# A change to a kernel

A Trainium2 kernel in raw Bass. Each change is traced through the code before it is run; then its result is given, and at the end why.

## The inputs

From the reference program:

~~~python
kernel_name = 'mk_adj_resnorm_d4_adj_r2_9ef161'
~~~

The reference program's inputs, by name, type and shape:

~~~text
x: float32 [64, 128, 384]
adj: float32 [64, 128, 128]
L0_gnn_W_left: float32 [384, 384]
L0_gnn_b_left: float32 [384]
L0_gnn_W_self: float32 [384, 384]
L0_gnn_b_self: float32 [384]
L0_gnn_W_right: float32 [384, 384]
L0_gnn_b_right: float32 [384]
L0_gnn_gamma: float32 [384]
L0_gnn_beta: float32 [384]
L1_gnn_Wq: float32 [384, 384]
L1_gnn_Wk: float32 [384, 384]
L1_gnn_Wv: float32 [384, 384]
L1_gnn_bv: float32 [384]
L1_gnn_Wo: float32 [384, 384]
L1_gnn_bo: float32 [384]
L2_gnn_W_left: float32 [2, 384, 384]
L2_gnn_W_right: float32 [2, 384, 384]
L2_gnn_W_lin: float32 [2, 384, 384]
L2_gnn_b_lin: float32 [2, 384]
L2_gnn_ln_a: float32 [2, 384]
L2_gnn_ln_b: float32 [2, 384]
L3_gnn_Wl: float32 [2, 384, 384]
L3_gnn_bl: float32 [2, 384]
L3_gnn_Ws: float32 [2, 384, 384]
L3_gnn_bs: float32 [2, 384]
L3_gnn_Wr: float32 [2, 384, 384]
L3_gnn_br: float32 [2, 384]
L3_gnn_ln_w: float32 [2, 384]
L3_gnn_ln_b: float32 [2, 384]
~~~

## The kernel

This version passes the check below. Parts that the changes do not touch are left out, as marked.

~~~python
import concourse.bass as bass
from concourse import mybir
from contextlib import ExitStack
G, N, D = 64, 128, 384
KT = D // 128
U = 4
HEADS, HEAD = 12, 32
HV = HEAD + 1
NB = 13
LO_ROW = 32
NG = 11
fp32 = mybir.dt.float32
# ... lines 13 to 19 left out
def is_live(K, c):
    return not isinstance(K, int) or 0 <= 2 * K + c < G
def steps(eng, body, tail, head=1):
    for c in range(-head, 2 * U):
        body(0, c)
    with eng.Fori(U, LAST - U // 2 + 1, U // 2) as K:
        for c in range(U):
            body(K, c)
    for c in range(U + tail):
        body(LAST, c)
# ... lines 30 to 32 left out
        core = Core(nc, ctx, x_in, adj_in, w_in, bias_in, gain_in)
        digcn(core, 0, x_in, x_in, scratch[0], bias=0, gain=0, closing=True)
        attention(core, 1, scratch[0], scratch[1])
        exp_gnn(core, 2, scratch[1], None, scratch[2], gain=2, bias=5)
        exp_gnn(core, 3, scratch[2], scratch[1], scratch[3], gain=4, bias=6)
        digcn(core, 4, scratch[3], None, scratch[4], bias=7, gain=6, closing=False)
        digcn(core, 5, scratch[4], scratch[3], out, bias=10, gain=8, closing=True)
WEIGHTS = [(0, 3), (3, 4), (7, 3), (10, 3), (13, 3), (16, 3)]
class Core:
    def __init__(self, nc, ctx, x_in, adj_in, w_in, bias_in, gain_in):
        self.nc, self.ctx, self.sems, self.phases_with = nc, ctx, {}, {}
        self.adj_in, self.w_in, self.bias_in, self.gain_in = adj_in, w_in, bias_in, gain_in
        self.ident = self.sb("ident", [128, 128])
# ... lines 46 to 55 left out
        self.banks = [ctx.enter_context(nc.psum_tensor(f"bank{i}", [128, 512], fp32)) for i in range(8)]
    def scalar(self, k):
        return self.scalars[:, k:k + 1]
    def sb(self, name, shape, dt=fp32):
        return self.ctx.enter_context(self.nc.sbuf_tensor(name, shape, dt))
# ... lines 61 to 74 left out
    def split_hi(self, act, n, m):
        act.wait_ge(self.sem(f"w_loaded{m}"), 16 * self.uses(n, m))
        act.activation(self.w_hi[:, n % 2, m], self.w_raw[:, m], ACT.Copy).then_inc(self.sem(f"w_hi{m}"), 1)
    def split_lo(self, pool, n, m):
        pool.wait_ge(self.sem(f"w_hi{m}"), self.uses(n, m))
        pool.tensor_tensor(self.w_lo[:, n % 2, m], self.w_raw[:, m],
                           self.w_hi[:, n % 2, m].bitcast(fp32), ALU.subtract).then_inc(self.sem(f"w_lo{m}"), 1)
# ... lines 82 to 84 left out
FIRST, OTHERS = slice(0, 3), slice(3, NB)
def bias_hi(core, act, raw, rows):
    act.wait_ge(core.sem("bias_clear"), 1 if rows is FIRST else 2)
    for p in (0, LO_ROW):
        act.activation(core.bias[p:p + 1, rows], raw[p:p + 1, rows], ACT.Copy).then_inc(core.sem("bias_hi"), 1)
def bias_lo(core, dve, raw, rows):
    dve.wait_ge(core.sem("bias_hi"), 2 if rows is FIRST else 4)
    p = slice(LO_ROW, LO_ROW + 1)
    dve.tensor_tensor(core.bias[p, rows], raw[p, rows], core.bias[p, rows].bitcast(fp32), ALU.subtract)\
# ... lines 94 to 98 left out
def setup_gpsimd(core, pool):
    s = core.sem
    for t in (core.ident, core.upper, core.lower, core.lowtri):
        pool.memset(t[:, :], 0.0 if t is core.ident else 1.0).then_inc(s("consts"), 1)
    pool.wait_ge(s("consts"), 4)
    for t, op, fill in ((core.ident, ALU.not_equal, 1.0), (core.lowtri, ALU.is_ge, 0.0), (core.lower, ALU.is_gt, 0.0)):
# ... lines 105 to 116 left out
def setup_vector(core, dve, raw):
    for rows in (FIRST, OTHERS):
        dve.memset(core.bias[:, rows].bitcast(fp32), 0.0).then_inc(core.sem("bias_clear"), 1)
# ... lines 120 to 123 left out
class Phase:
    def __init__(self, core, n):
        self.core, self.n, self.used = core, n, set()
# ... lines 127 to 134 left out
    def upto(self, name, K, c, per=1, extra=0):
        if isinstance(K, int):
            c = min(c, G - 1 - 2 * K)
        count = K * (2 * per) + (self.base(name) + c + 1) * per + extra
        return max(count, 0) if isinstance(K, int) else count
    def pairs(self, name, K, c, per=1, extra=0):
        if isinstance(K, int):
            c = min(c, G - 1 - 2 * K)
        count = K * per + (self.base(name) // 2 + c // 2 + 1) * per + extra
        return max(count, 0) if isinstance(K, int) else count
    def moved(self, name, K, c, slots, per):
        count = K * (2 * per // slots) + (self.base(f"{name}{c % slots}") // slots + c // slots + 1) * per
        return max(count, 0) if isinstance(K, int) else count
def mm3(pe, out, lhs, rhs, first, last):
    pe.matmul(out, lhs[0], rhs[0], start=first, stop=False)
    pe.matmul(out, lhs[0], rhs[1], start=False, stop=False)
    return pe.matmul(out, lhs[1], rhs[0], start=False, stop=last)
def tile_of(dram, K, c):
# ... lines 153 to 158 stand in the diff
    S, T, B = ph.sem, ph.upto, ph.moved
    temper = float(D) ** -0.5
    wh, wl = core.w_hi[:, n % 2], core.w_lo[:, n % 2]
    bT, bS, bL, bR, bH, bE, bC = (core.banks[i] for i in range(7))
    with ExitStack() as lc:
        sb = lambda name, shape, dt=fp32: lc.enter_context(nc.sbuf_tensor(f"{name}_{n}", shape, dt))
# ... lines 165 to 167 left out
        xT = [sb(f"xT{i}", [128, 2, KT, N], fp32r) for i in "hl"]
        xT32 = sb("xT32", [128, 2, KT, N])
# ... lines 170 to 183 left out
        MX, NM, ES, DS, RS, RI, DG = range(7)
# ... lines 185 to 188 left out
        with nc.Block() as block:
            @block.sync
            def _(sp):
                if n == 0:
                    setup_sync(core, sp, bias_raw)
                result, event = (o, "o") if closing else (y, "y")
                def body(K, c):
                    if is_live(K, c - 4):
# ... lines 197 to 205 stand in the diff
                        sp.dma_start(adj[:, sl], tile_of(core.adj_in, K, c + 2)).then_inc(S(f"adjacency{sl}"), 16)
                    if isinstance(K, int) and K == 0 and c == 0:
                        if n == 0:
                            sp.dma_start(core.gain[:, :, :], core.gain_in.unsqueeze(0).to_broadcast([128, NG, D]))\
                                .then_inc(core.sem("gain_loaded"), 16)
                        if n + 1 < len(WEIGHTS):
                            core.load_weights(sp, n + 1)
                    if closing and is_live(K, c + 1):
                        sp.wait_ge(S("y"), T("y", K, c + 1 - U))
                        sl = (c + 1) % U
                        sp.dma_start(res[:, sl], tile_of(res_src, K, c + 1)).then_inc(S(f"residual{sl}"), 16)
                steps(sp, body, 4, head=3)
# ... lines 218 to 220 left out
            def _(pe):
                pe.wait_ge(core.sem("consts"), 8 + len(SCALARS))
                def project(K, bank, m, c):
# ... lines 224 to 228 left out
                    for kt in range(KT):
                        last = mm3(pe, bank[:, 0:D], [v[:, c % 2, kt] for v in xT],
                                   [wh[:, m, kt], wl[:, m, kt]], False, kt == KT - 1)
                    return last
                def body(K, c):
                    if is_live(K, c):
                        pe.wait_ge(S("xT32"), T("xT32", K, c))
                        pe.wait_ge(S("exp"), T("exp", K, c - 1))
                        for kt in range(KT):
                            last = pe.matmul(bS[:, 0:N], xT32[:, c % 2, kt], xT32[:, c % 2, kt],
                                             start=kt == 0, stop=kt == KT - 1)
                        last.then_inc(S("scores"), 1)
                        pe.wait_ge(S("xT_lo"), T("xT_lo", K, c))
                        pe.wait_ge(S("hL_lo"), T("hL_lo", K, c - 1))
                        project(K, bL, 0, c).then_inc(S("hL_ps"), 1)
                    if is_live(K, c - 1):
                        pe.wait_ge(S("delta"), T("delta", K, c - 1))
                        pe.wait_ge(S("eT"), T("eT", K, c - 2))
                        pe.transpose(bE[:, 0:N], delta[:, (c - 1) % 2], core.ident[:, :]).then_inc(S("eT_ps"), 1)
# ... lines 248 to 261 stand in the diff
                    if is_live(K, c - 1):
                        pe.wait_ge(S("eT_lo"), T("eT_lo", K, c - 1))
                        pe.wait_ge(S("hL_lo"), T("hL_lo", K, c - 1))
                        pe.wait_ge(S("hR_lo"), T("hR_lo", K, c - 1))
                        pe.wait_ge(S("z"), T("z", K, c - 2))
                        mm3(pe, bC[:, 0:D], [v[:, 0] for v in eTs], [v[:, (c - 1) % 2] for v in hL], True, False)
                        mm3(pe, bC[:, 0:D], [v[:, 1] for v in eTs], [v[:, (c - 1) % 2] for v in hR], False, True)\
                            .then_inc(S("ctx"), 1)
                steps(pe, body, 1)
            @block.scalar
            def _(act):
                if n == 0:
                    setup_scalar(core, act, bias_raw)
                def body(K, c):
# ... lines 276 to 278 left out
                    if is_live(K, c):
# ... lines 280 to 283 left out
                        act.activation(hL[0][:, c % 2], bL[:, 0:D], ACT.Copy).then_inc(S("hL_hi"), 1)
                    if is_live(K, c - 2):
                        act.wait_ge(S("nmr"), T("nmr", K, c - 2))
                        act.activation(t[:, (c - 2) % 2], z[:, (c - 2) % 2], ACT.Identity, bias=col(c - 2, NMR),
                                       scale=col(c - 2, RSTD)).then_inc(S("t"), 1)
                    if is_live(K, c - 1):
                        act.wait_ge(S("eT"), T("eT", K, c - 1))
                        act.activation(eTs[0][:, :, :], eT[:, :, :], ACT.Copy).then_inc(S("eT_hi"), 1)
                    if is_live(K, c):
# ... lines 293 to 301 stand in the diff
                        act.activation(o[:, (c - 3) % 2], y[:, (c - 3) % 2], ACT.Identity, bias=col(c - 3, NMR2),
                                       scale=col(c - 3, RSTD2)).then_inc(S("o"), 1)
                    if is_live(K, c):
                        act.wait_ge(S("self_ps"), T("self_ps", K, c))
                        act.wait_ge(S("diag"), T("diag", K, c))
                        act.wait_ge(S("z"), T("z", K, c - 2))
                        act.activation(selfp[:, c % 2], bH[:, 0:D], ACT.Copy, scale=col(c, DG)).then_inc(S("self"), 1)
                steps(act, body, 3)
            @block.gpsimd
            def _(pool):
                if n == 0:
                    setup_gpsimd(core, pool)
                def body(K, c):
# ... lines 315 to 320 left out
                    if is_live(K, c - 3) and closing:
                        pool.wait_ge(S("agg2"), T("agg2", K, c - 3))
                        pool.tensor_tensor(col(c - 3, VE2), col(c - 3, AG2 + 1), core.scalar(EPS_OUTER), ALU.add).then_inc(S("veps2"), 1)
                        pool.wait_ge(S("veps2"), T("veps2", K, c - 3))
                        pool.tensor_tensor(col(c - 3, RSTD2), col(c - 3, VE2), core.scalar(INV_SQRT), ALU.pow).then_inc(S("rstd2"), 1)
                    if is_live(K, c - 1):
# ... lines 327 to 332 stand in the diff
                        tt = t[:, (c - 2) % 2]
                        pool.tensor_tensor(tt, tt, core.gain[:, gain], ALU.mult).then_inc(S("gained"), 1)
                        pool.wait_ge(S("gained"), T("gained", K, c - 2))
                        pool.tensor_tensor(tt, tt, core.gain[:, gain + 1], ALU.add).then_inc(S("shifted"), 1)
                steps(pool, body, 3)
            @block.vector
            def _(dve):
                if n == 0:
                    setup_vector(core, dve, bias_raw)
                def body(K, c):
# ... lines 343 to 349 left out
                    if is_live(K, c):
                        dve.wait_ge(S("scores"), T("scores", K, c))
# ... lines 352 to 362 left out
                    if is_live(K, c - 3):
                        dve.wait_ge(S("shifted"), T("shifted", K, c - 3))
                        if closing:
                            dve.wait_ge(S(f"residual{(c - 3) % U}"), B("residual", K, c - 3, U, 16))
                            dve.scalar_tensor_tensor(y[:, (c - 3) % 2], t[:, (c - 3) % 2], 0.0, res[:, (c - 3) % U],
                                                     op0=ALU.max, op1=ALU.add).then_inc(S("y"), 1)
                        else:
                            dve.wait_ge(S(f"stored{(c - 5) % 2}"), B("stored", K, c - 5, 2, 16))
                            dve.tensor_scalar(y[:, (c - 3) % 2], t[:, (c - 3) % 2], 0.0, None, ALU.max).then_inc(S("y"), 1)
                    if is_live(K, c):
                        dve.wait_ge(S("exp"), T("exp", K, c))
                        dve.wait_ge(S(f"adjacency{c % U}"), B("adjacency", K, c, U, 16))
# ... lines 375 to 395 left out
                    if is_live(K, c):
                        dve.wait_ge(S("hL_hi"), T("hL_hi", K, c))
                        dve.tensor_tensor(hL[1][:, c % 2], bL[:, 0:D], hL[0][:, c % 2].bitcast(fp32),
                                          ALU.subtract).then_inc(S("hL_lo"), 1)
# ... lines 400 to 404 left out
                    if is_live(K, c):
                        dve.wait_ge(S("rinv"), T("rinv", K, c))
                        dve.tensor_tensor_reduce(out=dscr[:, :], in0=delta[:, c % 2], in1=core.ident[:, :],
                                                 scale=col(c, RI), scalar=0.0, op0=ALU.mult, op1=ALU.add,
                                                 accum_out=col(c, DG)).then_inc(S("diag"), 1)
                    if is_live(K, c - 3) and closing:
                        dve.wait_ge(S("rstd2"), T("rstd2", K, c - 3))
                        dve.scalar_tensor_tensor(col(c - 3, NMR2), col(c - 3, AG2), -1.0, col(c - 3, RSTD2), op0=ALU.mult,
                                                 op1=ALU.mult).then_inc(S("nmr2"), 1)
                    if is_live(K, c):
# ... lines 415 to 425 stand in the diff
    ph = Phase(core, n)
    S, T, P2, B = ph.sem, ph.upto, ph.pairs, ph.moved
    temper = float(D) ** -0.5
    wh, wl = core.w_hi[:, n % 2], core.w_lo[:, n % 2]
    bG, (bT, bH, bU, bA, bC) = core.banks[0:3], core.banks[3:8]
    GP = 2 * KT
    with ExitStack() as lc:
        sb = lambda name, shape, dt=fp32: lc.enter_context(nc.sbuf_tensor(f"{name}_{n}", shape, dt))
        x = sb("x", [128, U, D])
# ... lines 435 to 440 stand in the diff
        mask = sb("mask", [128, 2, 2, N])
        w = sb("w", [128, 2, N])
        u = sb("u", [128, N])
        e = sb("e", [128, N])
        ea = sb("ea", [128, N])
        eTs = [sb(f"eT{i}", [128, 2, N], fp32r) for i in "hl"]
# ... lines 447 to 454 left out
        def xT_of(c):
            return [v[:, c // 2 % 2, :, c % 2] for v in xT]
        def tiles(bank):
            return bank[:, 0:D].rearrange("p (a b) -> p a b", a=KT)
        def chunk(v, j):
            return v[:, 2 * j:2 * j + 2].rearrange("p a b c -> p (a b c)")
        with nc.Block() as block:
            @block.sync
            def _(sp):
                if n + 1 < len(WEIGHTS):
                    core.load_weights(sp, n + 1)
                result, event = (o, "o") if closing else (y, "y")
                def body(K, c):
                    if is_live(K, c - 4):
# ... lines 469 to 477 stand in the diff
                        sl = (c + 3) % U
                        sp.dma_start(adj[:, sl], tile_of(core.adj_in, K, c + 3)).then_inc(S(f"adjacency{sl}"), 16)
                    if closing and is_live(K, c + 1):
                        sp.wait_ge(S("y"), T("y", K, c + 1 - U))
                        sl = (c + 1) % U
                        sp.dma_start(res[:, sl], tile_of(res_src, K, c + 1)).then_inc(S(f"residual{sl}"), 16)
                steps(sp, body, 4, head=4)
# ... lines 485 to 487 left out
            def _(pe):
# ... lines 489 to 491 left out
                def pair_product(K, c, j):
                    pe.wait_ge(S("g_lo"), P2("g_lo", K, c - 2, per=KT, extra=j - 2))
                    for k in (2 * j, 2 * j + 1):
                        cols = slice(k % KT * 128, (k % KT + 1) * 128)
                        for kt in range(KT):
                            last = mm3(pe, bG[j][:, k % 2 * 2 * N:(k % 2 + 1) * 2 * N],
                                       [wh[:, k // KT, kt, cols], wl[:, k // KT, kt, cols]],
                                       [v[:, c // 2 % 2, kt].rearrange("p a b -> p (a b)") for v in xT],
                                       kt == 0, kt == KT - 1)
                    last.then_inc(S("g_ps"), 1)
                def body(K, c):
                    if c % 2 == 0 and is_live(K, c):
                        pe.wait_ge(S("xT_lo"), T("xT_lo", K, c + 1))
# ... lines 505 to 516 left out
                    if is_live(K, c):
                        xh, xl = xT_of(c)
                        pe.wait_ge(S("h_lo"), T("h_lo", K, c - 1))
                        pe.matmul(bH[:, 0:D], core.ones[:, :], core.bias[:, bias], start=True, stop=False)
                        for kt in range(KT):
                            last = mm3(pe, bH[:, 0:D], [xh[:, kt], xl[:, kt]], [wh[:, 2, kt], wl[:, 2, kt]],
                                       False, kt == KT - 1)
                        last.then_inc(S("h_ps"), 1)
                        pe.wait_ge(S("g_lo"), P2("g_lo", K, c, per=KT))
                        pe.wait_ge(S("w"), T("w", K, c - 1))
                        for kt in range(KT):
                            last = mm3(pe, bU[:, 0:2 * N].rearrange("p (a b) -> p a b", a=2), [xh[:, kt], xl[:, kt]],
                                       [v[:, kt::KT, c % 2] for v in g], kt == 0, kt == KT - 1)
                        last.then_inc(S("u_ps"), 1)
                    if is_live(K, c + 1):
# ... lines 532 to 544 stand in the diff
                def g_hi(K, c, j):
                    if is_live(K, c):
                        act.wait_ge(S("g_ps"), P2("g_ps", K, c, per=KT, extra=j - 2))
                        act.activation(chunk(g[0], j), bG[j][:, :], ACT.Copy).then_inc(S("g_hi"), 1)
                def h_hi(K, c):
                    if is_live(K, c):
                        act.wait_ge(S("h_ps"), T("h_ps", K, c))
                        act.activation(h[0][:, c % 2, 0:D], bH[:, 0:D], ACT.Copy).then_inc(S("h_hi"), 1)
                def body(K, c):
# ... lines 554 to 561 left out
                    if is_live(K, c - 1):
                        act.wait_ge(S("ea"), T("ea", K, c - 1))
                        act.activation(eTs[0][:, (c - 1) % 2], ea[:, :], ACT.Copy).then_inc(S("eT_hi"), 1)
# ... lines 565 to 567 left out
                    if is_live(K, c - 2):
                        act.wait_ge(S("nq"), T("nq", K, c - 2))
                        act.activation(t[:, c % 2], bC[:, 0:D], ACT.Identity, bias=col(c, NQ), scale=col(c, Q))\
                            .then_inc(S("t"), 1)
                    if c % 2 == 1:
                        h_hi(K, c)
                    if is_live(K, c + 1):
# ... lines 575 to 582 stand in the diff
                        act.activation(o[:, (c - 3) % 2], y[:, (c - 3) % 2], ACT.Identity, bias=col(c - 3, NMR2),
                                       scale=col(c - 3, RSTD2)).then_inc(S("o"), 1)
                steps(act, body, 3, head=3)
            @block.gpsimd
            def _(pool):
                def body(K, c):
                    core.next_split(pool, core.split_lo, n, K, c)
                    if is_live(K, c):
                        pool.wait_ge(S(f"adjacency{c % U}"), B("adjacency", K, c, U, 16))
                        pool.wait_ge(S("w"), T("w", K, c - 2))
                        pool.tensor_tensor(mask[:, c % 2, 1], adj[:, c % U], core.upper[:, :], ALU.mult).then_inc(S("mask_r"), 1)
                        pool.wait_ge(S("adjT"), T("adjT", K, c))
                        pool.tensor_tensor(mask[:, c % 2, 0], adjT[:, c % 2], core.lowtri[:, :], ALU.mult).then_inc(S("mask_l"), 1)
                    if is_live(K, c - 2):
                        pool.wait_ge(S("agg"), T("agg", K, c - 2))
# ... lines 598 to 603 stand in the diff
                    if is_live(K, c - 3) and closing:
                        pool.wait_ge(S("agg2"), T("agg2", K, c - 3))
                        pool.tensor_tensor(col(c - 3, VE2), col(c - 3, AG2 + 1), core.scalar(EPS_OUTER), ALU.add).then_inc(S("veps2"), 1)
                        pool.wait_ge(S("veps2"), T("veps2", K, c - 3))
                        pool.tensor_tensor(col(c - 3, RSTD2), col(c - 3, VE2), core.scalar(INV_SQRT), ALU.pow).then_inc(S("rstd2"), 1)
                    if is_live(K, c - 2):
                        pool.wait_ge(S("t"), T("t", K, c - 2))
                        tt = t[:, c % 2]
# ... lines 612 to 618 stand in the diff
                def masked(K, c):
                    if is_live(K, c - 1):
                        dve.wait_ge(S("exp"), T("exp", K, c - 1))
                        dve.wait_ge(S("adjT"), T("adjT", K, c - 1))
                        dve.wait_ge(S("eT_lo"), T("eT_lo", K, c - 2))
                        dve.tensor_tensor(ea[:, :], e[:, :], adjT[:, (c - 1) % 2], ALU.mult).then_inc(S("ea"), 1)
                def ctx_stats(K, c):
# ... lines 626 to 633 left out
                def g_lo(K, c, j):
                    dve.wait_ge(S("g_hi"), P2("g_hi", K, c, per=KT, extra=j - 2))
                    dve.tensor_tensor(chunk(g[1], j), bG[j][:, :], chunk(g[0], j).bitcast(fp32),
                                      ALU.subtract).then_inc(S("g_lo"), 1)
                def body(K, c):
                    if is_live(K, c - 1):
                        dve.wait_ge(S("u_ps"), T("u_ps", K, c - 1))
# ... lines 641 to 651 left out
                    if is_live(K, c - 3):
                        dve.wait_ge(S("shifted"), T("shifted", K, c - 3))
                        if closing:
                            dve.wait_ge(S(f"residual{(c - 3) % U}"), B("residual", K, c - 3, U, 16))
                            dve.scalar_tensor_tensor(y[:, (c - 3) % 2], t[:, (c - 3) % 2], 0.0, res[:, (c - 3) % U],
                                                     op0=ALU.max, op1=ALU.add).then_inc(S("y"), 1)
                        else:
                            dve.wait_ge(S(f"stored{(c - 5) % 2}"), B("stored", K, c - 5, 2, 16))
# ... lines 660 to 689 left out
                    if is_live(K, c):
                        dve.wait_ge(S("h_hi"), T("h_hi", K, c))
                        dve.tensor_tensor(h[1][:, c % 2, 0:D], bH[:, 0:D], h[0][:, c % 2, 0:D].bitcast(fp32),
                                          ALU.subtract).then_inc(S("h_lo"), 1)
                    if is_live(K, c - 3) and closing:
                        dve.wait_ge(S("rstd2"), T("rstd2", K, c - 3))
# ... lines 696 to 704 stand in the diff
    ph = Phase(core, n)
    S, T, B = ph.sem, ph.upto, ph.moved
    scale = float(D) ** -0.5
    R = 128 // HEAD
    wh, wl = core.w_hi[:, n % 2], core.w_lo[:, n % 2]
    banks = core.banks
    eT_banks = banks[4:7]
    bOT, bV, bT, bY = banks[4:8]
    with ExitStack() as lc:
        sb = lambda name, shape, dt=fp32: lc.enter_context(nc.sbuf_tensor(f"{name}_{n}", shape, dt))
        x = sb("x", [128, U, D])
# ... lines 716 to 721 stand in the diff
        e = sb("e", [128, 2, HEADS, N])
        eT = sb("eT", [128, HEADS, N])
        half = sb("half", [128, HEADS, N // 2])
        quarter = sb("quarter", [128, HEADS, N // 4])
        oT = [sb(f"oT{i}", [128, KT, N], fp32r) for i in "hl"]
        y = sb("y", [128, 2, D])
        o = sb("o", [128, 2, D])
        hs = sb("hs", [128, 2, 6, HEADS])
        NM, SUM, ES, RI, EX, RK = range(6)
# ... lines 731 to 734 left out
        def xT_of(c):
            return [t[:, c // 2 % 2, :, c % 2] for t in xT]
        def tiles(bank):
            return bank[:, 0:D].rearrange("p (a b) -> p a b", a=KT)
# ... lines 739 to 743 left out
        with nc.Block() as block:
            @block.sync
            def _(sp):
                core.load_weights(sp, n + 1)
                def body(K, c):
                    if is_live(K, c - 5):
# ... lines 750 to 758 stand in the diff
                        sp.dma_start(adj[:, sl], tile_of(core.adj_in, K, c + 2)).then_inc(S(f"adjacency{sl}"), 16)
                    if is_live(K, c - 1):
                        sp.wait_ge(S("y"), T("y", K, c - 3))
                        sl = (c - 1) % 2
                        sp.dma_start(res[:, sl], tile_of(src, K, c - 1)).then_inc(S(f"resin{sl}"), 16)
                steps(sp, body, 5, head=4)
# ... lines 765 to 767 left out
            def _(pe):
                for m in range(4):
                    pe.wait_ge(core.sem(f"w_lo{m}"), core.uses(n, m))
                def scores(K, c):
                    pe.wait_ge(S("qk"), T("qk", K, c + 1, per=2))
                    pe.wait_ge(S("a_parts"), T("a_parts", K, c - 1, per=R))
                    for ct in range(KT):
                        for r in range(R):
                            rows = slice(r * HEAD, (r + 1) * HEAD)
                            last = pe.matmul(banks[r][:, ct * N:(ct + 1) * N], qk[rows, c // 2 % 2, ct, c % 2],
                                             qk[rows, c // 2 % 2, KT + ct, c % 2], start=True, stop=True)
                    last.then_inc(S("scores"), 1)
                def output_product(K, c):
                    pe.wait_ge(S("oT_lo"), T("oT_lo", K, c))
                    pe.wait_ge(S("y"), T("y", K, c - 1))
                    for kt in range(KT):
                        last = mm3(pe, bY[:, 0:D], [t[:, kt] for t in oT], [wh[:, 3, kt], wl[:, 3, kt]],
                                   kt == 0, kt == KT - 1)
                    last.then_inc(S("y_ps"), 1)
                def transpose_weights(K, c):
                    for b in range(KT):
                        pe.wait_ge(S("norm_parts"), T("norm_parts", K, c, per=R, extra=b - 2))
                        if b == 0:
# ... lines 791 to 798 stand in the diff
                def half_qk(K, c):
                    pe.wait_ge(S("xT_lo"), T("xT_lo", K, later(c)))
                    pe.wait_ge(S("qk"), T("qk", K, c - 1, per=2))
                    for k in range(KT):
                        if k != 1:
                            pe.wait_ge(S("a_parts"), T("a_parts", K, c - 2, per=R, extra=-3 if k == 0 else -2))
                        m, cols = c % 2, slice(k * 128, (k + 1) * 128)
                        for kt in range(KT):
                            last = mm3(pe, banks[k // 2][:, k % 2 * 2 * N:(k % 2 + 1) * 2 * N],
                                       [wh[:, m, kt, cols], wl[:, m, kt, cols]],
                                       [t[:, c // 2 % 2, kt].rearrange("p a b -> p (a b)") for t in xT],
                                       kt == 0, kt == KT - 1)
                        if k != 0:
                            last.then_inc(S("qk_ps"), 1)
                def values(K, c):
                    pe.wait_ge(S("eT_parts"), T("eT_parts", K, c - 1, per=KT, extra=-1))
                    pe.wait_ge(S("xT_lo"), T("xT_lo", K, c))
                    pe.matmul(bV[:, 0:D], core.ones[:, :], core.bias[:, 3], start=True, stop=False)
                    for kt in range(KT):
                        last = mm3(pe, bV[:, 0:D], [t[:, kt] for t in xT_of(c)], [wh[:, 2, kt], wl[:, 2, kt]],
                                   False, kt == KT - 1)
                    last.then_inc(S("v_ps"), 1)
                def weighted_values(K, c):
                    pe.wait_ge(S("eT_parts"), T("eT_parts", K, c, per=KT))
                    pe.wait_ge(S("v"), T("v", K, c))
                    for ct in range(KT):
                        for r in range(R):
                            head = R * ct + r
                            last = pe.matmul(bOT[r * HEAD:(r + 1) * HEAD, ct * N:(ct + 1) * N],
# ... lines 828 to 840 stand in the diff
                    if is_live(K, c - 2):
                        output_product(K, c - 2)
                    if is_live(K, c - 1):
                        transpose_weights(K, c - 1)
                    if is_live(K, c + 2):
                        half_qk(K, c + 2)
                    if is_live(K, c):
# ... lines 848 to 856 stand in the diff
                    act.wait_ge(S("max_parts"), T("max_parts", K, c, per=R, extra=r - 3))
                    for i in range(KT * r, KT * (r + 1)):
                        last = act.activation(e[:, c % 2, i], a[:, i], ACT.Exp, bias=hs[:, c % 2, NM, i:i + 1],
                                              accum_out=hs[:, c % 2, ES, i:i + 1])
                    last.then_inc(S("exp_parts"), 1)
                def body(K, c):
                    core.next_split(act, core.split_hi, n, K, c)
                    if is_live(K, c - 1):
                        act.wait_ge(S("v_ps"), T("v_ps", K, c - 1))
                        act.activation(v[:, (c - 1) % 2], bV[:, 0:D], ACT.Copy).then_inc(S("v"), 1)
                    if is_live(K, c - 2):
# ... lines 868 to 875 stand in the diff
                    if is_live(K, c - 1):
                        for b in range(KT):
                            act.wait_ge(S("eT_ps_parts"), T("eT_ps_parts", K, c - 1, per=KT, extra=b - 2))
                            act.activation(eT[:, 4 * b:4 * b + 4], eT_banks[b][:, :].rearrange("p (a b) -> p a b", a=4),
                                           ACT.Copy).then_inc(S("eT_parts"), 1)
                    if is_live(K, c):
                        exp_part(K, c, 2)
                        exp_part(K, c, 3)
                    if is_live(K, c + 2):
                        act.wait_ge(S("qk_ps"), T("qk_ps", K, c + 2, per=2, extra=-1))
                        act.activation(qk_blocks(c + 2, 0, 2), banks[0][:, :], ACT.Copy).then_inc(S("qk"), 1)
                        act.wait_ge(S("qk_ps"), T("qk_ps", K, c + 2, per=2))
                        act.activation(qk_blocks(c + 2, 2, 1), banks[1][:, 0:2 * N], ACT.Copy).then_inc(S("qk"), 1)
                steps(act, body, 4, head=4)
            @block.gpsimd
            def _(pool):
                def body(K, c):
                    core.next_split(pool, core.split_lo, n, K, c)
                    if is_live(K, c - 1):
                        m = hs[:, (c - 1) % 2]
                        pool.wait_ge(S("rkeep"), T("rkeep", K, c - 1))
                        for r in range(R):
                            part = slice(KT * r, KT * (r + 1))
# ... lines 899 to 901 left out
                    if is_live(K, c - 3):
                        pool.wait_ge(S("nmr2"), T("nmr2", K, c - 3))
                        pool.wait_ge(S(f"stored{(c - 5) % 2}"), B("stored", K, c - 5, 2, 16))
                    if is_live(K, c - 2):
                        pool.wait_ge(S(f"resin{c % 2}"), B("resin", K, c - 2, 2, 16))
# ... lines 907 to 911 left out
                    if is_live(K, c):
                        pool.wait_ge(S("a_parts"), T("a_parts", K, c, per=R))
# ... lines 914 to 922 left out
                steps(pool, body, 4)
            @block.vector
            def _(dve):
                def body(K, c):
                    if is_live(K, c - 2):
                        dve.wait_ge(S("oT_hi"), T("oT_hi", K, c - 2))
                        dve.tensor_tensor(oT[1][:, :, :], tiles(bOT), oT[0][:, :, :].bitcast(fp32),
# ... lines 930 to 936 stand in the diff
                        dve.wait_ge(S(f"adjacency{c % U}"), B("adjacency", K, c, U, 16))
                        dve.wait_ge(S("exp_parts"), T("exp_parts", K, c - 1, per=R))
                        dve.wait_ge(S("half"), T("half", K, c - 1))
                        for r in range(R):
                            part = slice(KT * r, KT * (r + 1))
                            dve.scalar_tensor_tensor(a[:, part], tiles(banks[r]), scale,
                                                     adj[:, c % U].unsqueeze(1).to_broadcast([128, KT, N]),
                                                     op0=ALU.mult, op1=ALU.add).then_inc(S("a_parts"), 1)
                            dve.wait_ge(S("a_parts"), T("a_parts", K, c, per=R, extra=r - 3))
# ... lines 946 to 961 left out
                    if is_live(K, c):
                        dve.wait_ge(S("exp_parts"), T("exp_parts", K, c, per=R))
                        dve.reciprocal(m[:, RI], m[:, ES]).then_inc(S("rinv"), 1)
                        dve.wait_ge(S("sum"), T("sum", K, c))
                        dve.tensor_tensor(m[:, EX], m[:, SUM], m[:, NM], ALU.logical_or).then_inc(S("extreme"), 1)
                        dve.wait_ge(S("extreme"), T("extreme", K, c))
                        dve.wait_ge(S("rinv"), T("rinv", K, c))
                        dve.scalar_tensor_tensor(m[:, RK], m[:, EX], 0.0, m[:, RI], op0=ALU.not_equal, op1=ALU.mult)\
                            .then_inc(S("rkeep"), 1)
                    if is_live(K, c - 2):
# ... lines 972 to 977 stand in the diff
    import concourse.bacc as _bacc
    from concourse import mybir as _mybir
    from concourse.bass_utils import run_bass_kernel_spmd as _run
    i = {k: _np.ascontiguousarray(v) for k, v in inputs.items()}
    mats = [i["L0_gnn_W_left"].T, i["L0_gnn_W_self"].T, i["L0_gnn_W_right"].T,
            i["L1_gnn_Wq"].T, i["L1_gnn_Wk"].T, i["L1_gnn_Wv"].T, i["L1_gnn_Wo"].T]
# ... lines 984 to 988 left out
    rows = [i["L0_gnn_b_left"], i["L0_gnn_b_self"], i["L0_gnn_b_right"], i["L1_gnn_bv"], i["L1_gnn_bo"],
            i["L2_gnn_b_lin"][0], i["L2_gnn_b_lin"][1]]
    for l in range(2):
        rows += [i["L3_gnn_bl"][l], i["L3_gnn_bs"][l], i["L3_gnn_br"][l]]
# ... lines 993 to 998 left out
    arrays = {"x": i["x"], "adj": i["adj"], "weights": w, "bias_rows": _np.stack(rows), "gain_rows": _np.stack(gains)}
# ... lines 1000 to 1006 left out
~~~

## The check

Each version is built for the chip and then run in the instruction-level simulator with its race detector on. The run must end, and the outputs must be finite and agree with the reference within bounds. A version can fail by a data race, a semaphore race, a deadlock, NaN or inf, wrong values, a read of memory that it has not written, or a refusal by the build. The simulator fills memory that was never written with NaN and refuses most reads of bytes that still belong to an earlier tile.

## Change 1, to the kernel above

~~~diff
--- before.py
+++ after.py
@@ -153,6 +153,12 @@
     if isinstance(K, int):
         return dram[2 * K + c]
     return dram[bass.ds(K * 2 + c, 1)].rearrange("a p d -> (a p) d")
+def load_blocks(sp, x, dram, K, c, landed):
+    graph = tile_of(dram, K, c)
+    blocks = graph.rearrange("(a i) (k b j) -> b i k a j", a=4, b=4, k=KT)
+    for b in range(4):
+        rows = slice(32 * b, 32 * (b + 1))
+        sp.dma_start(x[rows].rearrange("p (k a j) -> p k a j", k=KT, a=4), blocks[b]).then_inc(landed, 16)
 def digcn(core, n, x_src, res_src, dst, bias, gain, closing):
     nc = core.nc
     ph = Phase(core, n)
@@ -197,9 +203,9 @@
                         sp.wait_ge(S(event), T(event, K, c - 4))
                         sp.dma_start(tile_of(dst, K, c - 4), result[:, c % 2]).then_inc(S(f"stored{c % 2}"), 16)
                     if is_live(K, c + 3):
-                        sp.wait_ge(S("xT_ps"), T("xT_ps", K, c + 3 - U))
+                        sp.wait_ge(S("xT32"), T("xT32", K, c + 3 - U))
                         sl = (c + 3) % U
-                        sp.dma_start(x[:, sl], tile_of(x_src, K, c + 3)).then_inc(S(f"loaded{sl}"), 16)
+                        load_blocks(sp, x[:, sl], x_src, K, c + 3, S(f"loaded{sl}"))
                     if is_live(K, c + 2):
                         sp.wait_ge(S("delta"), T("delta", K, c + 2 - U))
                         sl = (c + 2) % U
@@ -248,14 +254,6 @@
                     if is_live(K, c):
                         pe.wait_ge(S("hR_lo"), T("hR_lo", K, c - 1))
                         project(K, bR, 2, c).then_inc(S("hR_ps"), 1)
-                    if is_live(K, c + 1):
-                        pe.wait_ge(S(f"loaded{(c + 1) % U}"), B("loaded", K, c + 1, U, 16))
-                        pe.wait_ge(S("xT_lo"), T("xT_lo", K, c))
-                        pe.wait_ge(S("xT32"), T("xT32", K, c))
-                        for kt in range(KT):
-                            last = pe.transpose(bT[:, kt * N:(kt + 1) * N], x[:, (c + 1) % U, kt * 128:(kt + 1) * 128],
-                                                core.ident[:, :])
-                        last.then_inc(S("xT_ps"), 1)
                     if is_live(K, c):
                         pe.wait_ge(S("self"), T("self", K, c - 1))
                         project(K, bH, 1, c).then_inc(S("self_ps"), 1)
@@ -293,9 +291,9 @@
                         act.wait_ge(S("hR_ps"), T("hR_ps", K, c))
                         act.activation(hR[0][:, c % 2], bR[:, 0:D], ACT.Copy).then_inc(S("hR_hi"), 1)
                     if is_live(K, c + 1):
-                        act.wait_ge(S("xT_ps"), T("xT_ps", K, c + 1))
-                        act.activation(xT[0][:, (c + 1) % 2], bT[:, 0:D], ACT.Copy).then_inc(S("xT_hi"), 1)
-                        act.activation(xT32[:, (c + 1) % 2], bT[:, 0:D], ACT.Copy).then_inc(S("xT32"), 1)
+                        act.wait_ge(S("xT32"), T("xT32", K, c + 1))
+                        act.wait_ge(S("self_ps"), T("self_ps", K, c - 1))
+                        act.activation(xT[0][:, (c + 1) % 2], xT32[:, (c + 1) % 2], ACT.Copy).then_inc(S("xT_hi"), 1)
                     if is_live(K, c - 3) and closing:
                         act.wait_ge(S("nmr2"), T("nmr2", K, c - 3))
                         act.wait_ge(S(f"stored{(c - 5) % 2}"), B("stored", K, c - 5, 2, 16))
@@ -327,6 +325,10 @@
                         pool.wait_ge(S("eT_hi"), T("eT_hi", K, c - 1))
                         pool.tensor_tensor(eTs[1][:, :, :], eT[:, :, :], eTs[0][:, :, :].bitcast(fp32),
                                            ALU.subtract).then_inc(S("eT_lo"), 1)
+                    if is_live(K, c + 1):
+                        pool.wait_ge(S("xT_hi"), T("xT_hi", K, c + 1))
+                        pool.tensor_tensor(xT[1][:, (c + 1) % 2], xT32[:, (c + 1) % 2], xT[0][:, (c + 1) % 2].bitcast(fp32),
+                                           ALU.subtract).then_inc(S("xT_lo"), 1)
                     if is_live(K, c - 2):
                         pool.wait_ge(S("t"), T("t", K, c - 2))
                         pool.wait_ge(core.sem("gain_loaded"), 16)
@@ -415,11 +417,12 @@
                         dve.wait_ge(S("hR_hi"), T("hR_hi", K, c))
                         dve.tensor_tensor(hR[1][:, c % 2], bR[:, 0:D], hR[0][:, c % 2].bitcast(fp32),
                                           ALU.subtract).then_inc(S("hR_lo"), 1)
-                    if is_live(K, c + 1):
-                        dve.wait_ge(S("xT32"), T("xT32", K, c + 1))
-                        dve.tensor_tensor(xT[1][:, (c + 1) % 2], bT[:, 0:D], xT[0][:, (c + 1) % 2].bitcast(fp32),
-                                          ALU.subtract).then_inc(S("xT_lo"), 1)
-                steps(dve, body, 3)
+                    if is_live(K, c + 2):
+                        dve.wait_ge(S(f"loaded{(c + 2) % U}"), B("loaded", K, c + 2, U, 64))
+                        dve.wait_ge(S("scores"), T("scores", K, c))
+                        dve.wait_ge(S("xT_lo"), T("xT_lo", K, c))
+                        dve.transpose(xT32[:, c % 2].rearrange("p a b -> p (a b)"), x[:, (c + 2) % U]).then_inc(S("xT32"), 1)
+                steps(dve, body, 3, head=2)
 def exp_gnn(core, n, x_src, res_src, dst, gain, bias):
     nc = core.nc
     closing = res_src is not None
@@ -435,6 +438,7 @@
         res = sb("res", [128, U, D]) if closing else None
         adj = sb("adj", [128, U, N])
         xT = [sb(f"xT{i}", [128, 2, KT, 2, N], fp32r) for i in "hl"]
+        xT32 = sb("xT32", [128, KT, N])
         g = [sb(f"g{i}", [128, GP, 2, N], fp32r) for i in "hl"]
         h = [sb(f"h{i}", [128, 2, D + 2], fp32r) for i in "hl"]
         adjT = sb("adjT", [128, 2, N])
@@ -469,9 +473,9 @@
                         sp.wait_ge(S(event), T(event, K, c - 4))
                         sp.dma_start(tile_of(dst, K, c - 4), result[:, c % 2]).then_inc(S(f"stored{c % 2}"), 16)
                     if is_live(K, c + 4):
-                        sp.wait_ge(S("xT_ps"), T("xT_ps", K, c + 4 - U))
+                        sp.wait_ge(S("xT32"), T("xT32", K, c + 4 - U))
                         sl = (c + 4) % U
-                        sp.dma_start(x[:, sl], tile_of(x_src, K, c + 4)).then_inc(S(f"loaded{sl}"), 16)
+                        load_blocks(sp, x[:, sl], x_src, K, c + 4, S(f"loaded{sl}"))
                     if is_live(K, c + 3):
                         sp.wait_ge(S("mask_r"), T("mask_r", K, c + 3 - U))
                         sp.wait_ge(S("adjT_ps"), T("adjT_ps", K, c + 3 - U))
@@ -532,13 +536,6 @@
                         pe.wait_ge(S(f"adjacency{(c + 1) % U}"), B("adjacency", K, c + 1, U, 16))
                         pe.wait_ge(S("adjT"), T("adjT", K, c))
                         pe.transpose(bA[:, 0:N], adj[:, (c + 1) % U], core.ident[:, :]).then_inc(S("adjT_ps"), 1)
-                    if is_live(K, c + 3):
-                        pe.wait_ge(S(f"loaded{(c + 3) % U}"), B("loaded", K, c + 3, U, 16))
-                        pe.wait_ge(S("xT_lo"), T("xT_lo", K, c + 2))
-                        for kt in range(KT):
-                            last = pe.transpose(bT[:, kt * N:(kt + 1) * N], x[:, (c + 3) % U, kt * 128:(kt + 1) * 128],
-                                                core.ident[:, :])
-                        last.then_inc(S("xT_ps"), 1)
                 steps(pe, body, 2, head=3)
             @block.scalar
             def _(act):
@@ -575,8 +572,9 @@
                         act.wait_ge(S("adjT_ps"), T("adjT_ps", K, c + 1))
                         act.activation(adjT[:, (c + 1) % 2], bA[:, 0:N], ACT.Copy).then_inc(S("adjT"), 1)
                     if is_live(K, c + 3):
-                        act.wait_ge(S("xT_ps"), T("xT_ps", K, c + 3))
-                        act.activation(xT_of(c + 3)[0], tiles(bT), ACT.Copy).then_inc(S("xT_hi"), 1)
+                        act.wait_ge(S("xT32"), T("xT32", K, c + 3))
+                        act.wait_ge(S("u_ps"), T("u_ps", K, c - 1))
+                        act.activation(xT_of(c + 3)[0], xT32[:, :, :], ACT.Copy).then_inc(S("xT_hi"), 1)
                     if is_live(K, c - 3) and closing:
                         act.wait_ge(S("nmr2"), T("nmr2", K, c - 3))
                         act.wait_ge(S(f"stored{(c - 5) % 2}"), B("stored", K, c - 5, 2, 16))
@@ -598,6 +596,10 @@
                         pool.tensor_tensor(col(c, VE), col(c, AG + 1), core.scalar(UNBIASED), ALU.mult).then_inc(S("var1"), 1)
                         pool.wait_ge(S("var1"), T("var1", K, c - 2))
                         pool.tensor_tensor(col(c, SD), col(c, VE), core.scalar(SQRT), ALU.pow).then_inc(S("sigma"), 1)
+                    if is_live(K, c + 3):
+                        pool.wait_ge(S("xT_hi"), T("xT_hi", K, c + 3))
+                        pool.tensor_tensor(xT_of(c + 3)[1], xT32[:, :, :], xT_of(c + 3)[0].bitcast(fp32), ALU.subtract)\
+                            .then_inc(S("xT_lo"), 1)
                     if is_live(K, c - 1):
                         pool.wait_ge(S("eT_hi"), T("eT_hi", K, c - 1))
                         pool.tensor_tensor(eTs[1][:, (c - 1) % 2], ea[:, :], eTs[0][:, (c - 1) % 2].bitcast(fp32), ALU.subtract).then_inc(S("eT_lo"), 1)
@@ -612,7 +614,7 @@
                         pool.tensor_tensor(tt, tt, core.gain[:, gain], ALU.mult).then_inc(S("gained"), 1)
                         pool.wait_ge(S("gained"), T("gained", K, c - 2))
                         pool.tensor_tensor(tt, tt, core.gain[:, gain + 1], ALU.add).then_inc(S("shifted"), 1)
-                steps(pool, body, 3, head=2)
+                steps(pool, body, 3, head=3)
             @block.vector
             def _(dve):
                 dve.memset(h[0][:, :, D:D + 2].bitcast(fp32), 1.0).then_inc(core.sem("ones_columns"), 1)
@@ -696,9 +698,9 @@
                         dve.scalar_tensor_tensor(col(c - 3, NMR2), col(c - 3, AG2), -1.0, col(c - 3, RSTD2), op0=ALU.mult,
                                                  op1=ALU.mult).then_inc(S("nmr2"), 1)
                     if is_live(K, c + 3):
-                        dve.wait_ge(S("xT_hi"), T("xT_hi", K, c + 3))
-                        dve.tensor_tensor(xT_of(c + 3)[1], tiles(bT), xT_of(c + 3)[0].bitcast(fp32), ALU.subtract)\
-                            .then_inc(S("xT_lo"), 1)
+                        dve.wait_ge(S(f"loaded{(c + 3) % U}"), B("loaded", K, c + 3, U, 64))
+                        dve.wait_ge(S("xT_lo"), T("xT_lo", K, c + 2))
+                        dve.transpose(xT32[:, :, :].rearrange("p a b -> p (a b)"), x[:, (c + 3) % U]).then_inc(S("xT32"), 1)
                 steps(dve, body, 3, head=3)
 def attention(core, n, src, dst):
     nc = core.nc
@@ -716,6 +718,7 @@
         res = sb("res", [128, 2, D])
         adj = sb("adj", [128, U, N])
         xT = [sb(f"xT{i}", [128, 2, KT, 2, N], fp32r) for i in "hl"]
+        xT32 = sb("xT32", [128, KT, N])
         qk = sb("qk", [128, 2, 2 * KT, 2, N])
         v = sb("v", [128, 2, D])
         a = sb("a", [128, HEADS, N])
@@ -750,9 +753,9 @@
                         sp.wait_ge(S("o"), T("o", K, c - 5))
                         sp.dma_start(tile_of(dst, K, c - 5), o[:, (c - 5) % 2]).then_inc(S(f"stored{(c - 5) % 2}"), 16)
                     if is_live(K, c + 4):
-                        sp.wait_ge(S("xT_ps"), T("xT_ps", K, c + 4 - U))
+                        sp.wait_ge(S("xT32"), T("xT32", K, c + 4 - U))
                         sl = (c + 4) % U
-                        sp.dma_start(x[:, sl], tile_of(src, K, c + 4)).then_inc(S(f"loaded{sl}"), 16)
+                        load_blocks(sp, x[:, sl], src, K, c + 4, S(f"loaded{sl}"))
                     if is_live(K, c + 2):
                         sp.wait_ge(S("a_parts"), T("a_parts", K, c + 2 - U, per=R))
                         sl = (c + 2) % U
@@ -791,8 +794,6 @@
                             pe.wait_ge(S("oT_lo"), T("oT_lo", K, c - 1))
                         if b == 1:
                             pe.wait_ge(S("v"), T("v", K, c))
-                        if b == 2:
-                            pe.wait_ge(S("xT_lo"), T("xT_lo", K, c + 4))
                         for i in range(4):
                             last = pe.transpose(eT_banks[b][:, i * N:(i + 1) * N], e[:, c % 2, 4 * b + i], core.ident[:, :])
                         last.then_inc(S("eT_ps_parts"), 1)
@@ -828,13 +829,6 @@
                                              v[:, c % 2, head * HEAD:(head + 1) * HEAD], eT[:, KT * r + ct],
                                              start=True, stop=True)
                     last.then_inc(S("oT_ps"), 1)
-                def transpose_x(K, c):
-                    pe.wait_ge(S(f"loaded{c % U}"), B("loaded", K, c, U, 16))
-                    pe.wait_ge(S("eT_parts"), T("eT_parts", K, c - 5, per=KT))
-                    pe.wait_ge(S("xT_lo"), T("xT_lo", K, c - 1))
-                    for kt in range(KT):
-                        last = pe.transpose(bT[:, kt * N:(kt + 1) * N], x[:, c % U, kt * 128:(kt + 1) * 128], core.ident[:, :])
-                    last.then_inc(S("xT_ps"), 1)
                 def body(K, c):
                     if is_live(K, c):
                         scores(K, c)
@@ -848,9 +842,7 @@
                         values(K, c)
                     if is_live(K, c - 1):
                         weighted_values(K, c - 1)
-                    if is_live(K, c + 4):
-                        transpose_x(K, c + 4)
-                steps(pe, body, 2, head=4)
+                steps(pe, body, 2, head=2)
             @block.scalar
             def _(act):
                 def exp_part(K, c, r):
@@ -868,8 +860,9 @@
                         act.wait_ge(S("oT_ps"), T("oT_ps", K, c - 2))
                         act.activation(oT[0][:, :, :], tiles(bOT), ACT.Copy).then_inc(S("oT_hi"), 1)
                     if is_live(K, c + 3):
-                        act.wait_ge(S("xT_ps"), T("xT_ps", K, c + 3))
-                        act.activation(xT_of(c + 3)[0], tiles(bT), ACT.Copy).then_inc(S("xT_hi"), 1)
+                        act.wait_ge(S("xT32"), T("xT32", K, c + 3))
+                        act.wait_ge(S("v_ps"), T("v_ps", K, c - 1))
+                        act.activation(xT_of(c + 3)[0], xT32[:, :, :], ACT.Copy).then_inc(S("xT_hi"), 1)
                     if is_live(K, c):
                         exp_part(K, c, 0)
                         exp_part(K, c, 1)
@@ -930,7 +923,7 @@
                                           ALU.subtract).then_inc(S("oT_lo"), 1)
                     if is_live(K, c + 3):
                         dve.wait_ge(S("xT_hi"), T("xT_hi", K, c + 3))
-                        dve.tensor_tensor(xT_of(c + 3)[1], tiles(bT), xT_of(c + 3)[0].bitcast(fp32), ALU.subtract)\
+                        dve.tensor_tensor(xT_of(c + 3)[1], xT32[:, :, :], xT_of(c + 3)[0].bitcast(fp32), ALU.subtract)\
                             .then_inc(S("xT_lo"), 1)
                     if is_live(K, c):
                         dve.wait_ge(S("scores"), T("scores", K, c))
@@ -972,6 +965,10 @@
                         dve.wait_ge(S("rstd2"), T("rstd2", K, c - 2))
                         dve.scalar_tensor_tensor(col(c, NMR2), col(c, AG2), -1.0, col(c, RSTD2), op0=ALU.mult,
                                                  op1=ALU.mult).then_inc(S("nmr2"), 1)
+                    if is_live(K, c + 4):
+                        dve.wait_ge(S(f"loaded{c % U}"), B("loaded", K, c + 4, U, 64))
+                        dve.wait_ge(S("xT_lo"), T("xT_lo", K, c + 3))
+                        dve.transpose(xT32[:, :, :].rearrange("p a b -> p (a b)"), x[:, c % U]).then_inc(S("xT32"), 1)
                 steps(dve, body, 4, head=4)
 def kernel(**inputs):
     import numpy as _np
~~~

### Trace

1. Hunks in order.
- `load_blocks`: four DMAs per graph, 32 partitions each, one semaphore, 64 per graph.
- `digcn` SP: x slot guard becomes `xT32`. PE: x transpose through bank `bT` removed. ACT: `xT[0]` made from SBUF `xT32`, guarded by `self_ps`. Pool: takes over `xT_lo`. DVE: 32x32 transposes graph c+2 into `xT32[:, c % 2]`, head=2.
- `exp_gnn`: single `xT32` [128, KT, N]; SP guard and load; PE transpose removed; ACT `xT_hi` from `xT32` with a `u_ps` guard; Pool `xT_lo(c+3)` inserted before `eT_lo`, head=3; DVE transposes c+3 at the end of its body.
- `attention`: single `xT32`; SP; PE waits and `transpose_x` removed, head=2; ACT guard `v_ps`; DVE `xT_lo` reads `xT32`, and a transpose of c+4 ends its body.

2. Does the layout come out as a full transpose? `blocks[b]` has shape [32 i, 3 k, 4 a, 32 j], so x[32b+i, 128k+32a+j] = graph[32a+i, 128k+32b+j]. The Trainium skill's VectorE page states that the DVE transpose works on independent 32x32 blocks. After it, the value at [32b+j, 128k+32a+i] is graph[32a+i, 128k+32b+j], hence out[p, k, n] = graph[n, 128k+p]. That is the layout `xT` needs. Operands are fp32 in SBUF, [128, 384] on both sides. Each source run is 128 bytes and a DMA has 384 runs, far from the descriptor limit.

3. Can the `loaded` wait pass early with four DMAs on one semaphore? `B("loaded", K, c, U, 64)` adds 32 per K, 64 per four graphs, and one graph adds 4*16 = 64 to its slot. For graph 0 the wait is base+64, the full sum of all four DMAs. The slot's next load (graph 4) waits `xT32` for graph 0, whose producer already waited for that 64. All three phase kinds now add 64, so a base carried between phases scales alike. No partial count can satisfy the wait.

4. `digcn`, buffer hazards. `xT32` slot c%2 is rewritten for c+2 after `scores(c)` (PE read it) and `xT_lo(c)` (Pool read it, itself after `xT_hi(c)`, the ACT read). `xT[0]` slot (c+1)%2 is rewritten after `self_ps(c-1)`. PE matmuls complete in order, and H is the last of the three projections of c-1, so L and R are done as well. Pool's write of `xT[1]` follows `xT_hi(c+1)`. First trips: DVE body(-2) transposes graph 0, ACT body(-1) makes hi(0), Pool body(-1) makes lo(0), PE body(0) uses it. Pool reads SBUF only, as its lack of PSUM access requires.

5. `digcn`, can the new order cycle? Pool body(c) has `rstd2(c-3)` before `xT_lo(c+1)`, and the latter needs `xT_hi(c+1)` from ACT body(c), fed by `xT32(c+1)` from DVE body(c-1). DVE body(c) waits `rstd2(c-3)`, which stands in front of Pool's new block. DVE's closing transpose in body(c) needs `xT_lo(c)`, from Pool body(c-1). At c=3: `rstd2(0)` needs `agg2(0)`, which depends on y(0), written near the start of DVE body 3. Nothing printed loops back, though Pool's lines 315 to 320 are left out.

6. `attention`. The transpose of graph c+3 sits at the end of DVE body(c-1); ACT body(c) makes hi(c+3) after `v_ps(c-1)` from PE body(c-1); DVE body(c) makes lo(c+3) at its start. Single `xT32` reuse waits `xT_lo(c+3)` before graph c+4 is written. For PE head=2, body(-2) runs `half_qk(0)`, needing lo for the first pair, made by DVE bodies -3 and -2. Both `half_qk` reads of the pair containing c-1 precede `values(c-1)` on PE, so `v_ps(c-1)` covers them. The removed `b == 2` wait protected `bT` from a transpose that no longer exists.

7. `exp_gnn`, buffer hazards. `xT32` is rewritten for c+3 after `xT_lo(c+2)`, which covers the Pool read and, through `xT_hi`, the ACT read. The half of `xT` belonging to c-1 is rewritten after `u_ps(c-1)`. That product itself waits for the whole pair's `g_lo`, so the pair products are done. The data side is ordered.

8. `exp_gnn`, does the position of Pool's `xT_lo(c+3)` fit? Pool body(c), in order: mask, sigma(c-2), then `pool.wait_ge(S("xT_hi"), T("xT_hi", K, c + 3))`, then eT_lo(c-1), then, when closing, `rstd2(c-3)`. Who makes `xT_hi(c+3)`? ACT in body(c), after `act.wait_ge(S("xT32"), T("xT32", K, c + 3))`. Who makes `xT32(c+3)`? Only DVE, as the last item of body(c). Just above that item DVE has, for closing, `dve.wait_ge(S("rstd2"), T("rstd2", K, c - 3))`. And `rstd2(c-3)` is incremented only by Pool in body(c), behind the wait on `xT_hi(c+3)`.

9. With numbers, phase 3 (`exp_gnn(core, 3, scratch[2], scratch[1], ...)`, so closing is true). Bodies -3 to 2 have no live c-3, so the `rstd2` wait is skipped and graphs 0 to 5 pass. At c=3: DVE waits for `rstd2` of graph 0, base+1. Pool has incremented it base times and stands in body 3 at `xT_hi(6)`, base+7. ACT stands at `xT32(6)`, base+7. DVE has made graphs 0 to 5 only, base+6, and cannot reach graph 6's transpose. DVE waits on Pool, Pool on ACT, ACT on DVE.

10. Could another increment break the ring? The clip `min(c, G - 1 - 2*K)` is inactive for graph 6, and the base includes phase 0's and any earlier counts in full, so earlier phases leave none over. Each engine queue issues in order, so Pool cannot go around its wait. Before the change Pool had no `xT_hi` wait; DVE did the low part itself, and PE fed bank `bT`. In phase 2 `closing` is false, so the `rstd2` wait is absent there.

11. Weighing. Layout, counts and buffer reuse hold in the printed lines. The ring in phase 3 at c=3 arises on every schedule; no printed access before it is unordered. Forecast: the run gets through the earlier phases and hangs in the closing `exp_gnn`, with DVE, Pool and ACT waiting on each other.

Verdict before the run: it deadlocks (chance of passing: 3 in 100).

### Result

The version deadlocked.

~~~text
DeadlockException: Deadlock detected!
simulate(): machine quiescent with 12 timeline(s) still parked — deadlock:
  Core 0: PL waits for ACT, ACT waits for DVE, DVE waits for PL.
  The program has branches, so an instruction said to be still to come may never run.
  Core 0: PL is stuck at I-10885 (TensorTensor, kernel.py:601): xT_hi (Sem149) is 198 and must be >= 199. ACT I-10529 (Activation, kernel.py:577) would add 1, but comes 1 instruction after I-10528, where ACT is stuck; 41 more instructions would add to it.
  Core 0: ACT is stuck at I-10528 (EventSemaphore, just before kernel.py:577): xT32 (Sem104) is 198 and must be >= 199. DVE I-11326 (StreamTranspose, kernel.py:703) would add 1, but comes 2 instructions after I-11323, where DVE is stuck; 41 more instructions would add to it.
  Core 0: DVE is stuck at I-11323 (TensorScalarPtr, kernel.py:698): rstd2 (Sem166) is 128 and mus
~~~

## Trying a fix

Steps 8 and 9 name this ring. The message gives Pool `xT_hi` 198 against 199, ACT `xT32` 198 against 199, and DVE `rstd2` 128; its target is cut off. Pool must increment `rstd2(c-3)` before it waits for `xT_hi(c+3)`.

~~~diff
--- before.py
+++ after.py
@@ -597,16 +597,16 @@
                         pool.wait_ge(S("var1"), T("var1", K, c - 2))
                         pool.tensor_tensor(col(c, SD), col(c, VE), core.scalar(SQRT), ALU.pow).then_inc(S("sigma"), 1)
+                    if is_live(K, c - 1):
+                        pool.wait_ge(S("eT_hi"), T("eT_hi", K, c - 1))
+                        pool.tensor_tensor(eTs[1][:, (c - 1) % 2], ea[:, :], eTs[0][:, (c - 1) % 2].bitcast(fp32), ALU.subtract).then_inc(S("eT_lo"), 1)
+                    if is_live(K, c - 3) and closing:
+                        pool.wait_ge(S("agg2"), T("agg2", K, c - 3))
+                        pool.tensor_tensor(col(c - 3, VE2), col(c - 3, AG2 + 1), core.scalar(EPS_OUTER), ALU.add).then_inc(S("veps2"), 1)
+                        pool.wait_ge(S("veps2"), T("veps2", K, c - 3))
+                        pool.tensor_tensor(col(c - 3, RSTD2), col(c - 3, VE2), core.scalar(INV_SQRT), ALU.pow).then_inc(S("rstd2"), 1)
                     if is_live(K, c + 3):
                         pool.wait_ge(S("xT_hi"), T("xT_hi", K, c + 3))
                         pool.tensor_tensor(xT_of(c + 3)[1], xT32[:, :, :], xT_of(c + 3)[0].bitcast(fp32), ALU.subtract)\
                             .then_inc(S("xT_lo"), 1)
-                    if is_live(K, c - 1):
-                        pool.wait_ge(S("eT_hi"), T("eT_hi", K, c - 1))
-                        pool.tensor_tensor(eTs[1][:, (c - 1) % 2], ea[:, :], eTs[0][:, (c - 1) % 2].bitcast(fp32), ALU.subtract).then_inc(S("eT_lo"), 1)
-                    if is_live(K, c - 3) and closing:
-                        pool.wait_ge(S("agg2"), T("agg2", K, c - 3))
-                        pool.tensor_tensor(col(c - 3, VE2), col(c - 3, AG2 + 1), core.scalar(EPS_OUTER), ALU.add).then_inc(S("veps2"), 1)
-                        pool.wait_ge(S("veps2"), T("veps2", K, c - 3))
-                        pool.tensor_tensor(col(c - 3, RSTD2), col(c - 3, VE2), core.scalar(INV_SQRT), ALU.pow).then_inc(S("rstd2"), 1)
                     if is_live(K, c - 2):
                         pool.wait_ge(S("t"), T("t", K, c - 2))
~~~

Pool now finishes `eT_lo(c-1)` and `rstd2(c-3)` first, so DVE reaches `xT32(c+3)` and releases ACT, then Pool. `xT_lo(c+3)` is next needed by the DVE transpose ending body(c+1), and PE needs it later. Counts, space and buffer guards stay. The risk is a left-out DVE wait or a race in phases 3 to 5 that the hang hid; phase 2 ran with nearly this order, so a pass is likely. Chance of passing: 90 in 100.

The patched version passed the check.

The run confirms that this order passes in both `exp_gnn` phases and that all six phases complete, though not on a chip. In the failing version phase 2 had run with `xT_lo(c+3)` ahead of `eT_lo(c-1)`, so only the patched run tests the new order there. The patch cures the fault and keeps the whole change. It gives up Pool's freedom to make `xT_lo(c+3)` ahead of `eT_lo(c-1)` and `rstd2(c-3)`. The cause's "must increment" is too strong: DVE's transpose could instead stand ahead of its `rstd2` wait (not run). No other printed place shows the slip.

## Why change 1 failed

The deciding rule comes from the code: each engine executes its waits in program order, so an increment placed behind a wait cannot help to satisfy that wait. Before the change DVE made the low part itself, behind its `rstd2` wait, and Pool's `rstd2` depended on nothing from graph c+3. A chip would hang too (not run): the Trainium skill's page on debugging hangs lists an unsatisfiable set of semaphore waits as a cause.

The trace in hindsight. Steps 8 and 9 decided it. Step 3's 32 per K and 64 per slot, and step 2's 384 runs, also recount. One sentence of step 6 is wrong in its reason: in attention `bT` is also `eT_banks[2]`, so the removed `b == 2` wait kept the weight transpose, which still exists, from overwriting the transposed x there. The wait could go because x no longer passes through that bank.

Step 5 left Pool's omitted lines open in `digcn`. The failing run finished phases 0 to 2, and the patched version completes all of them, which settles that doubt as well as the waits in step 6, where `half_qk` also uses the unprinted `later`. Step 10 took the carried bases on trust, and the message's counts confirm them.

To carry over. When a block with a wait moves to another engine's queue, follow its producer back and check that nothing it needs waits for an increment placed later on that queue, in the same iteration or a later one. Test the first iteration in which the conditional `closing` waits become live.
